# A change to a kernel

A Trainium2 kernel in raw Bass. Each change is traced through the code before it is run; then its result is given, and at the end why.

## The inputs

The reference program's inputs, by name, type and shape:

~~~text
r_x: int32 [2048, 24]
L0_rec_emb: float32 [24001, 32]
L0_rec_se_w1: float32 [3, 24]
L0_rec_se_w2: float32 [24, 3]
L0_rec_bl_W: float32 [276, 32, 32]
L0_rec_bl_b: float32 [276, 32]
L0_rec_w1: float32 [17664, 64]
L0_rec_b1: float32 [64]
L0_rec_g1: float32 [64]
L0_rec_be1: float32 [64]
L0_rec_w2: float32 [64, 32]
L0_rec_b2: float32 [32]
L0_rec_g2: float32 [32]
L0_rec_be2: float32 [32]
L0_rec_w3: float32 [32, 1]
L0_rec_b3: float32 [1]
~~~

## The kernel

This version passes the check below. Lines that stand in the diff are not repeated here, as marked.

~~~python
from contextlib import ExitStack
import concourse.bass as bass
from concourse import mybir
F32 = mybir.dt.float32
F32R = mybir.dt.float32r
I32 = mybir.dt.int32
ALU = mybir.AluOpType
ACT = mybir.ActivationFunctionType
PARTS = 128
# ... lines 10 to 17 stand in the diff
    nb = F // FIELDS_PER_BLOCK
    first = [i * F - i * (i + 1) // 2 for i in range(F)]
# ... lines 20 to 41 stand in the diff
    groups, placed, tiles = plan_groups(F)
    M1, M2 = w1.shape[1], w3.shape[0]
    R = se_w1.shape[0]
    pair_weights = np.zeros((E, 4 * tiles, E), bl_W.dtype)
    mlp_weights = np.zeros((4, E, len(groups), 2, M1), w1.dtype)
    biases = np.zeros((4, E, len(groups)), bl_b.dtype)
    w1_of_pair = w1.reshape(2, -1, E, M1)
    for p, tile, q, g in placed:
        pair_weights[:, 4 * tile + q, :] = bl_W[p]
        mlp_weights[q, :, g, :, :] = w1_of_pair[:, p].transpose(1, 0, 2)
        biases[q, :, g] = bl_b[p]
    down = np.repeat(se_w1.T.reshape(-1, 4, R).transpose(1, 0, 2), E, axis=0)
    up = np.zeros((4, E, F * E), se_w2.dtype)
    up[:, 0:R, :] = np.repeat(se_w2.T, E, axis=1)
    vectors1 = np.zeros((PARTS, 3), b1.dtype)
    vectors1[0:M1] = np.stack([b1, g1, be1], axis=1)
    vectors2 = np.zeros((M2, 5), b2.dtype)
    vectors2[:, 0:4] = np.stack([b2, g2, be2, w3[:, 0]], axis=1)
    vectors2[0, 4] = b3[0]
    return {"pair_weights": pair_weights.reshape(E, -1), "mlp_weights": mlp_weights.reshape(PARTS, -1),
            "biases": biases.reshape(PARTS, -1), "down": down.reshape(PARTS, -1), "up": up.reshape(PARTS, -1),
            "vectors1": vectors1, "vectors2": vectors2}
def build(nc, x, emb, w2, pair_weights, mlp_weights, biases, down, up, vectors1, vectors2, out):
    B, F = x.shape
    rows, E = emb.shape
    vocab = (rows - 1) // F
    M1, M2 = w2.shape
    NB = F // FIELDS_PER_BLOCK
    R = down.shape[1] // NB
    NCH = B // CB
    TB = CB // PARTS
# ... lines 73 to 86 stand in the diff
        def ps(name, shape, dt=F32):
            return ctx.enter_context(nc.psum_tensor(name, shape, dt))
        def sem(name):
            return ctx.enter_context(nc.semaphore(name))
        pairW = sb("pairW", [PARTS, NT * PARTS], F32R)
        mlpW = sb("mlpW", [PARTS, NG, 2, M1])
        pair_bias = sb("pair_bias", [PARTS, NG])
        gate_down = sb("gate_down", [PARTS, NB, R])
        gate_up = sb("gate_up", [PARTS, F * E], F32R)
        ident = sb("ident", [PARTS, PARTS])
        fold = sb("fold", [PARTS, M1])
        w2s = sb("w2s", [M1, M2])
        vec1 = sb("vec1", [PARTS, 3])
        vec2 = sb("vec2", [M2, 5])
        w3s, b3s = vec2[:, 3:4], vec2[0:1, 4:5]
        EV_COLS = 2 * NB * CB
        work = sb("work", [PARTS, EV_COLS + B + Q_SLOTS * 2 * CB])
        raw = work[:, 0:NT * PARTS]
        EV = work[:, 0:EV_COLS].rearrange("p (s j b) -> p s j b", s=2, j=NB)
        H = work[:, EV_COLS:EV_COLS + B]
        Q = work[:, EV_COLS + B:EV_COLS + B + Q_SLOTS * 2 * CB].rearrange("p (k s b) -> p k s b", k=Q_SLOTS, s=2)
        EVnext = sb("EVnext", [PARTS, 2, NB, CB])
        HL = sb("HL", [PARTS, 2, 2, 2, CB], F32R)
        stack = sb("stack", [PARTS, STACK_SLOTS, 2, CB], F32R)
        nat = sb("nat", [PARTS, TB, F * E])
        a_stack = sb("a_stack", [PARTS, CB], F32R)
        up_raw = EVnext[:, 1, :, :].rearrange("p j b -> p (j b)")[:, 0:F * E]
        xs = sb("xs", [PARTS, B // PARTS, F], I32)
        field_base = sb("field_base", [PARTS, TB, F], I32)
        idx = sb("idx", [PARTS, TB, F], I32)
        stats1 = sb("stats1", [M1, NCH, 6])
        stats2 = sb("stats2", [M2, NCH, 6])
        bn = sb("bn", [M1, 2, 8])
        act1 = nat[0:M1, :, :].rearrange("p t c -> p (t c)")[:, 0:B]
# ... lines 121 to 130 stand in the diff
                 "stat2 norm2 sd2 act2_done out_lin prob_done stored").split()
        S = {n: sem(n) for n in names}
        (x_in, base_done, idx_done, idx_seen, ident_clear, ident_done, fold_ready, a_clear, up_in, hi_up, up_ready,
         down_in, hi_w, pairW_ready, mlpW_in, bias_in, vectors_in, t_done, en_ready, z_done, a_ready, a_split, b_done, vn_ready,
         hi_ready, lo_ready, y_done, q_done, q_free, acc_free, folded, stat1, norm1, sd1, act1_done, lin2_done,
         lin2_ready, stat2, norm2, sd2, act2_done, out_lin, prob_done, stored) = [S[n] for n in names]
        w_in = [sem(f"w_in{k}") for k in range(W_PIECES)]
        gathered = [sem(f"gathered{J}") for J in range(NB)]
        ev_in = [sem(f"ev_in{J}") for J in range(NB)]
        stack_in = [sem(f"stack_in{s}") for s in range(STACK_SLOTS)]
        def stack_landed(i, n):
            return (n * per_slot[slot_of[i]] + users.index(i) // STACK_SLOTS + 1) * 64
        W_COLS = NT * PARTS // W_PIECES
        xv = x.rearrange("(t p) f -> p t f", p=PARTS)
        block = ctx.enter_context(nc.Block())
        @block.sync
        def _(sp):
            sp.dma_start(xs[:], xv).then_inc(x_in, 16)
            sp.dma_start(up_raw, up).then_inc(up_in, 16)
            for k in range(W_PIECES):
                for q in range(4):
                    sp.dma_start(raw[q * E:(q + 1) * E, k * W_COLS:(k + 1) * W_COLS],
                                 pair_weights[:, k * W_COLS:(k + 1) * W_COLS]).then_inc(w_in[k], 16)
            sp.dma_start(gate_down[:].rearrange("p j r -> p (j r)"), down).then_inc(down_in, 16)
            sp.dma_start(pair_bias[:], biases).then_inc(bias_in, 16)
            mlpW_rows = mlpW[:].rearrange("p g a m -> p (g a m)")
            for k in range(MLP_PIECES):
                cols = slice(k * NG * 2 * M1 // MLP_PIECES, (k + 1) * NG * 2 * M1 // MLP_PIECES)
                sp.dma_start(mlpW_rows[:, cols], mlp_weights[:, cols]).then_inc(mlpW_in, 16)
            sp.dma_start(vec1[:], vectors1).then_inc(vectors_in, 16)
            sp.dma_start(vec2[:], vectors2).then_inc(vectors_in, 16)
            sp.dma_start(w2s[:], w2).then_inc(vectors_in, 16)
            def value(v):
                return v if isinstance(v, int) else sp.to_reg(v)
            def swap(J, n):
                landed = value(n * 32 + 16)
                split = value(n * (2 * NB) + 2 * J + 2)
                read = value(n * NG + (last_full_of_block[J] or 0) + 1)
                sp.wait_ge(ev_in[J], landed)
                if J >= 1:
                    sp.wait_ge(lo_ready, split)
                if last_full_of_block[J] is not None:
                    sp.wait_ge(q_done, read)
# ... lines 174 to 180 stand in the diff
                        sp.wait_ge(q_done, read)
                    sp.dma_start(EV[:, :, J, :], EVnext[:, :, J, :]).then_inc(ev_in[J], 16)
                def build_stack(i):
                    I, r, slot = i // 4, i % 4, slot_of[i]
                    split = value(n * (2 * NB) + 2 * I + 2)
                    sharing = users[slot::STACK_SLOTS]
                    k = sharing.index(i)
                    if k:
                        through = value(n * NG + last_of_field[sharing[k - 1]] + 1)
                    elif not is_first:
                        through = value((n - 1) * NG + last_of_field[sharing[-1]] + 1)
                    sp.wait_ge(lo_ready, split)
                    if k or not is_first:
                        sp.wait_ge(y_done, through)
                    for q in range(4):
                        sp.dma_start(stack[q * E:(q + 1) * E, slot, :, :].bitcast(F32),
# ... lines 197 to 216 stand in the diff
        @block.gpsimd
        def _(pool):
            nc.gpsimd.iota(field_base[:], pattern=[[0, TB], [vocab, F]], base=0, channel_multiplier=0
                           ).then_inc(base_done, 1)
            pool.wait_ge(ident_clear, 1)
            nc.gpsimd.affine_select(out=ident[:], in_=ident[:], compare_op=ALU.not_equal, fill=1.0, base=0,
                                    pattern=[[-1, PARTS]], channel_multiplier=1).then_inc(ident_done, 1)
            pool.wait_ge(base_done, 1)
            pool.wait_ge(x_in, 16)
            def gather(n, is_first):
# ... lines 227 to 233 stand in the diff
                pool.sem_inc(idx_seen, 1)
                for J in range(NB):
                    for t in range(TB):
                        for f in range(FIELDS_PER_BLOCK * J, FIELDS_PER_BLOCK * (J + 1)):
                            nc.gpsimd.indirect_dma_start(
                                nat[:, t, f * E:(f + 1) * E], None, emb,
                                bass.IndirectOffsetOnAxis(ap=idx[:, t, f:f + 1], axis=0)).then_inc(gathered[J], 16)
# ... lines 241 to 331 stand in the diff
            pe.wait_ge(vectors_in, 16 * 3)
            for n in range(NCH):
                nc.tensor.matmul(banks[n][0:M1, :], fold[:], H[:, n * CB:(n + 1) * CB],
                                 start=True, stop=True).then_inc(folded, 1)
            for n in range(NCH):
                pe.wait_ge(act1_done, n + 1)
                nc.tensor.matmul(banks[n][0:M2, :], w2s[:], act1[:, n * CB:(n + 1) * CB],
                                 start=True, stop=True).then_inc(lin2_done, 1)
            for n in range(NCH):
                pe.wait_ge(act2_done, n + 1)
                nc.tensor.matmul(banks[n][0:1, :], w3s, act2[:, n * CB:(n + 1) * CB],
                                 start=True, stop=True).then_inc(out_lin, 1)
        @block.scalar
        def _(act):
            act.wait_ge(up_in, 16)
            nc.scalar.copy(gate_up[:], up_raw).then_inc(hi_up, 1)
            for k in range(W_PIECES):
# ... lines 349 to 371 stand in the diff
                    act.wait_ge(y_done, n * NG + 1)
                elif J >= 2:
                    for i in users:
# ... lines 375 to 398 stand in the diff
                            high(0, n + 1)
# ... lines 400 to 413 stand in the diff
                nc.scalar.activation(bn[0:width, layer, 3:4], bn[0:width, layer, 2:3], ACT.Sqrt).then_inc(sd, 1)
                if layer == 0:
                    act.wait_ge(norm1, 4)
                    for n in range(NCH):
                        nc.scalar.activation(act1[:, n * CB:(n + 1) * CB], banks[n][0:M1, :], ACT.Relu,
                                             scale=bn[0:M1, 0, 5:6], bias=bn[0:M1, 0, 7:8]).then_inc(act1_done, 1)
                else:
                    act.wait_ge(norm2, 4)
                    for n in range(NCH):
                        nc.scalar.activation(act2[:, n * CB:(n + 1) * CB], lin2[:, n * CB:(n + 1) * CB], ACT.Relu,
                                             scale=bn[0:M2, 1, 5:6], bias=bn[0:M2, 1, 7:8]).then_inc(act2_done, 1)
            for n in range(NCH):
                act.wait_ge(out_lin, n + 1)
                nc.scalar.activation(probs[:, n * CB:(n + 1) * CB], banks[n][0:1, :], ACT.Sigmoid, bias=b3s
                                     ).then_inc(prob_done, 1)
        @block.vector
        def _(dve):
            nc.vector.memset(ident[:], 0.0).then_inc(ident_clear, 1)
            nc.vector.memset(a_stack[:].bitcast(F32), 0.0).then_inc(a_clear, 1)
            dve.wait_ge(ident_done, 1)
            for a in range(2):
                nc.vector.tensor_copy(fold[a * M1:(a + 1) * M1, :], ident[a * M1:(a + 1) * M1, a * M1:(a + 1) * M1]
                                      ).then_inc(fold_ready, 1)
            dve.wait_ge(hi_up, 1)
            for q in (1, 3):
                rows = gate_up[q * E:(q + 1) * E, :]
                nc.vector.tensor_tensor(rows, up_raw[q * E:(q + 1) * E, :], rows.bitcast(F32), ALU.subtract
                                        ).then_inc(up_ready, 1)
            for k in range(W_PIECES):
                dve.wait_ge(hi_w, k + 1)
                cols = pairW[2 * E:4 * E, k * W_COLS:(k + 1) * W_COLS]
                nc.vector.tensor_tensor(cols, raw[2 * E:4 * E, k * W_COLS:(k + 1) * W_COLS], cols.bitcast(F32),
                                        ALU.subtract).then_inc(pairW_ready, 1)
            def split_hidden(n):
                dve.wait_ge(a_ready, n + 1)
# ... lines 449 to 458 stand in the diff
                for s in range(2):
# ... lines 460 to 495 stand in the diff
                    (stat1, sd1, norm1, stats1, vec1, M1), (stat2, sd2, norm2, stats2, vec2, M2))):
                for n in range(NCH):
                    if layer == 0:
                        dve.wait_ge(folded, n + 1)
                        nc.vector.bn_stats(stats[:, n, :], banks[n][0:M1, :]).then_inc(stat, 1)
                    else:
                        dve.wait_ge(lin2_done, n + 1)
                        nc.vector.tensor_scalar(lin2[:, n * CB:(n + 1) * CB], banks[n][0:M2, :], vec2[:, 0:1], None,
                                                ALU.add).then_inc(lin2_ready, 1)
                        dve.wait_ge(lin2_ready, n + 1)
                        nc.vector.bn_stats(stats[:, n, :], lin2[:, n * CB:(n + 1) * CB]).then_inc(stat, 1)
                col = [bn[0:width, layer, k:k + 1] for k in range(8)]
                dve.wait_ge(stat, NCH)
                nc.vector.bn_aggr(bn[0:width, layer, 0:2], stats[:].rearrange("p n k -> p (n k)")).then_inc(stat, 1)
                dve.wait_ge(stat, NCH + 1)
                nc.vector.tensor_scalar(col[2], col[1], BN_EPS, None, ALU.add).then_inc(stat, 1)
                dve.wait_ge(sd, 1)
                nc.vector.reciprocal(col[4], col[3]).then_inc(norm, 1)
                dve.wait_ge(norm, 1)
                nc.vector.tensor_tensor(col[5], col[4], vec[0:width, 1:2], ALU.mult).then_inc(norm, 1)
                dve.wait_ge(norm, 2)
                nc.vector.tensor_tensor(col[6], col[5], col[0], ALU.mult).then_inc(norm, 1)
                dve.wait_ge(norm, 3)
                nc.vector.tensor_tensor(col[7], vec[0:width, 2:3], col[6], ALU.subtract).then_inc(norm, 1)
_PLACED = ["pair_weights", "mlp_weights", "biases", "down", "up", "vectors1", "vectors2"]
def kernel(**inputs):
    import numpy as np
    import concourse.bacc as bacc
    from concourse.bass_utils import run_bass_kernel_spmd
    nc = bacc.Bacc("TRN2", target_bir_lowering=False, num_devices=1)
    given = {name.removeprefix("L0_rec_"): np.asarray(a) for name, a in inputs.items()}
    F, E = given["r_x"].shape[1], given["emb"].shape[1]
    placed = lay_out(F, E, *[given[n] for n in ("bl_W", "bl_b", "w1", "se_w1", "se_w2", "b1", "g1", "be1",
                                                "b2", "g2", "be2", "w3", "b3")])
    arrays, args = {}, []
    for name, a in [("x", given["r_x"]), ("emb", given["emb"]), ("w2", given["w2"])] + [(n, placed[n]) for n in _PLACED]:
        a = np.ascontiguousarray(a)
        arrays[f"in_{name}"] = a
        args.append(nc.dram_tensor(f"in_{name}", a.shape, mybir.dt.from_np(a.dtype), kind="ExternalInput").ap())
    out = nc.dram_tensor("out_prob", (arrays["in_x"].shape[0],), F32, kind="ExternalOutput").ap()
    build(nc, *args, out)
    r = run_bass_kernel_spmd(nc, [arrays], core_ids=[0])
    return r.results[0]["out_prob"]
~~~

## The check

Each version is built for the chip and then run in the instruction-level simulator with its race detector on. The run must end, and the outputs must be finite and agree with the reference within bounds. A version can fail by a data race, a semaphore race, a deadlock, NaN or inf, wrong values, a read of memory that it has not written, or a refusal by the build. The simulator fills memory that was never written with NaN and refuses most reads of bytes that still belong to an earlier tile. The race detector takes semaphore waits and drains, with what follows from them, as order. Queue order serves between TensorE's matmuls and transposes, except in the row-tile case below; on another engine it does not order a compute instruction's write after an earlier compute instruction's read, whatever the distance. It also counts as data races, when nothing orders them, two engines on one PSUM bank and 32-partition quadrant, reads included; two matmuls from different row tiles of one tiling mode into one bank and quadrant; and two Pool instructions in which different Q7 cores both read or both write the same 16 partitions, the cores being counted from each operand's start partition. A wait on an engine's compute instruction covers its earlier compute instructions. Most reads of SBUF or PSUM bytes last written under another tensor's name are refused, padding included.

## Change 1, to the kernel above

~~~diff
--- before.py
+++ after.py
@@ -10,8 +10,15 @@
 FIELDS_PER_BLOCK = 4
 STACK_SLOTS = 6
 Q_SLOTS = 3
+Y_SLOTS = 3
 W_PIECES = 4
 MLP_PIECES = 2
+ROWS_AT, ROWS_APART = 56, 1
+HIDDEN_AT = 62
+GATES_AT, GATES_APART = 64, 1
+FIRST_SPLIT_AT = 66
+SPLIT_AT = {3: 1, 14: 2, 28: 3, 43: 4, 58: 5}
+HIGH_LEAD = 1
 CB = 512
 BN_EPS = 1e-5
 def plan_groups(F):
@@ -20,22 +27,29 @@
     def pair(i, j):
         return first[i] + j - i - 1
     groups, placed, tiles = [], [], 0
+    def full_groups(i):
+        nonlocal tiles
+        for J in range(i // 4 + 1, nb):
+            for q in range(4):
+                placed.append((pair(i, 4 * J + q), tiles, q, len(groups)))
+            groups.append((J, [(i, tiles)], True))
+            tiles += 1
     for I in range(nb):
         i0, i1, i2, i3 = range(4 * I, 4 * I + 4)
-        for i in (i0, i1, i3, i2):
-            for J in range(I + 1, nb):
-                for q in range(4):
-                    placed.append((pair(i, 4 * J + q), tiles, q, len(groups)))
-                groups.append((J, [(i, tiles)], True))
-                tiles += 1
+        full_groups(i0)
+        full_groups(i1)
+        x_at = len(groups)
+        groups.append((I, [(i0, tiles), (i1, tiles + 1)], False))
+        first_tile, tiles = tiles, tiles + 4
+        full_groups(i2)
+        y_at = len(groups)
+        groups.append((I, [(i1, first_tile + 2), (i2, first_tile + 3)], False))
+        full_groups(i3)
         for q, j in ((1, i1), (2, i2), (3, i3)):
-            placed.append((pair(i0, j), tiles, q, len(groups)))
-        placed.append((pair(i1, i3), tiles + 1, 0, len(groups)))
-        groups.append((I, [(i0, tiles), (i1, tiles + 1)], False))
-        placed.append((pair(i1, i2), tiles + 2, 2, len(groups)))
-        placed.append((pair(i2, i3), tiles + 3, 3, len(groups)))
-        groups.append((I, [(i1, tiles + 2), (i2, tiles + 3)], False))
-        tiles += 4
+            placed.append((pair(i0, j), first_tile, q, x_at))
+        placed.append((pair(i1, i3), first_tile + 1, 0, x_at))
+        placed.append((pair(i1, i2), first_tile + 2, 2, y_at))
+        placed.append((pair(i2, i3), first_tile + 3, 3, y_at))
     return groups, placed, tiles
 def lay_out(F, E, bl_W, bl_b, w1, se_w1, se_w2, b1, g1, be1, b2, g2, be2, w3, b3):
     import numpy as np
@@ -73,14 +87,22 @@
     assert E * FIELDS_PER_BLOCK == PARTS and M1 == 64 and B % CB == 0
     groups, _, NT = plan_groups(F)
     NG = len(groups)
-    users = list(dict.fromkeys(i for _, parts, _ in groups for i, _ in parts))
+    NPAIR = NB // 2
+    plain_steps = [("group", g) for g in range(NG)]
+    full_steps = []
+    for g in range(NG):
+        full_steps += [("rows", k) for k in range(NPAIR) if g == ROWS_AT + k * ROWS_APART]
+        full_steps += [("gates", k) for k in range(NPAIR) if g == GATES_AT + k * GATES_APART]
+        full_steps.append(("group", g))
+    assert len(full_steps) % Y_SLOTS == 0 and NG % Y_SLOTS == 0 and NG % Q_SLOTS == 0
+    users = sorted({i for _, parts, _ in groups for i, _ in parts})
     slot_of = {i: k % STACK_SLOTS for k, i in enumerate(users)}
     per_slot = [len(users[s::STACK_SLOTS]) for s in range(STACK_SLOTS)]
     last_of_field = {i: max(g for g, (_, parts, _) in enumerate(groups) if i in [a for a, _ in parts]) for i in users}
     last_full_of_block = {J: max([g for g, (b, _, f) in enumerate(groups) if b == J and f], default=None)
                           for J in range(NB)}
     last_of_block = {J: max(g for g, (b, _, _) in enumerate(groups) if b == J) for J in range(NB)}
-    first_of_block = {I: min(g for g, (_, parts, _) in enumerate(groups) if parts[0][0] // 4 == I) for I in range(NB)}
+    first_of_field = {i: min(g for g, (_, parts, _) in enumerate(groups) if i in [a for a, _ in parts]) for i in users}
     with ExitStack() as ctx:
         def sb(name, shape, dt=F32):
             return ctx.enter_context(nc.sbuf_tensor(name, shape, dt))
@@ -121,10 +143,9 @@
         lin2 = EVnext[0:M2].rearrange("p s j b -> p (s j b)")[:, 0:B]
         act2 = EVnext[0:M2].rearrange("p s j b -> p (s j b)")[:, B:2 * B]
         probs = EVnext[0:1].rearrange("p s j b -> p (s j b)")[:, 2 * B:3 * B]
-        Y = [ps(f"Y{k}", [PARTS, 2, CB]) for k in range(2)]
+        Y = [ps(f"Y{k}", [PARTS, 2, CB]) for k in range(Y_SLOTS)]
         acc = ps("acc", [PARTS, CB])
-        T = [ps(f"T{k}", [PARTS, CB]) for k in range(2)]
-        gate = ps("gate", [PARTS, CB])
+        gate = ps("gate", [PARTS, CB])[0:R, :]
         names = ("x_in base_done idx_done idx_seen ident_clear ident_done fold_ready a_clear up_in hi_up up_ready "
                  "down_in hi_w pairW_ready mlpW_in bias_in vectors_in t_done en_ready z_done a_ready a_split b_done vn_ready "
                  "hi_ready lo_ready y_done q_done q_free acc_free folded stat1 norm1 sd1 act1_done lin2_done lin2_ready "
@@ -174,7 +195,7 @@
                 sp.dma_start(EV[0:E, :, J, :], EV[3 * E:4 * E, :, J, :]).then_inc(ev_in[J], 16)
             def feed(n, is_first):
                 def take(J):
-                    made = value(n * NB + J + 1)
+                    made = value(n * NPAIR + J // 2 + 1)
                     read = value((n - 1) * NG + last_of_block[J] + 1)
                     sp.wait_ge(vn_ready, made)
                     if not is_first:
@@ -197,20 +218,24 @@
                                      HL[r * E:(r + 1) * E, I % 2, :, q % 2, :].bitcast(F32)).then_inc(stack_in[slot], 16)
                 if is_first:
                     sp.wait_ge(pairW_ready, W_PIECES)
+                build_stack(users[0])
                 take(1)
-                build_stack(users[0])
+                if not is_first:
+                    swap(NB - 1, n - 1)
                 for J in range(2, NB):
                     take(J)
                 build_stack(users[1])
                 take(0)
                 swap(0, n)
-                for k, i in enumerate(users[2:]):
-                    if k % 4 == 0 and i > 4:
-                        swap(i // 4, n)
-                    build_stack(i)
+                later = [(last_of_field[users[k - STACK_SLOTS]] if k >= STACK_SLOTS else 0, build_stack, (i,))
+                         for k, i in enumerate(users) if k >= 2]
+                later += [(last_full_of_block[J], swap, (J, n)) for J in range(1, NB - 1)]
+                for _, move, which in sorted(later, key=lambda m: m[0]):
+                    move(*which)
             feed(0, True)
             with sp.Fori(1, NCH) as n:
                 feed(n, False)
+            swap(NB - 1, NCH - 1)
             sp.wait_ge(prob_done, NCH)
             sp.dma_start(out.rearrange("(o b) -> o b", o=1), probs).then_inc(stored, 16)
             sp.wait_ge(stored, 16)
@@ -227,7 +252,7 @@
                 if not is_first:
                     for J in range(NB):
                         pool.wait_ge(gathered[J], n * (16 * FIELDS_PER_BLOCK * TB))
-                    pool.wait_ge(t_done, n * NB)
+                    pool.wait_ge(t_done, n * NPAIR)
                 nc.gpsimd.tensor_tensor(idx[:], xs[:, bass.ds(n * TB, TB), :], field_base[:], ALU.add
                                         ).then_inc(idx_done, 1)
                 pool.wait_ge(idx_done, n + 1)
@@ -241,91 +266,92 @@
             gather(0, True)
             with pool.Fori(1, NCH) as n:
                 gather(n, False)
-        PREP_T = 47
-        PREP_Z = 49
-        PREP_B = 55
-        PREP_S = 67
-        SPLIT_AT = {3: 1, 20: 2, 38: 3, 47: 4, 63: 5}
         @block.tensor
         def _(pe):
-            def transpose_block(J, n, is_first):
-                pe.wait_ge(gathered[J], (n + 1) * (16 * FIELDS_PER_BLOCK * TB))
-                if J >= 2:
-                    pe.wait_ge(en_ready, n * NB + J - 1)
-                elif not is_first:
-                    pe.wait_ge(vn_ready, n * NB + J - 1)
-                for t in range(TB):
-                    mm = nc.tensor.transpose(T[J % 2][:, t * PARTS:(t + 1) * PARTS],
-                                             nat[:, t, J * PARTS:(J + 1) * PARTS], ident[:])
+            def fill_rows(k, slot, n):
+                for J in (2 * k, 2 * k + 1):
+                    pe.wait_ge(gathered[J], (n + 1) * (16 * FIELDS_PER_BLOCK * TB))
+                    for t in range(TB):
+                        mm = nc.tensor.transpose(Y[slot][:, J % 2, t * PARTS:(t + 1) * PARTS],
+                                                 nat[:, t, J * PARTS:(J + 1) * PARTS], ident[:])
                 mm.then_inc(t_done, 1)
-            def gate_hidden(J, n, is_first):
-                pe.wait_ge(en_ready, n * NB + J + 1)
-                if J == 0 and not is_first:
+            def gate_hidden(k, n, is_first):
+                pe.wait_ge(en_ready, n * NPAIR + k + 1)
+                if k == 0 and not is_first:
                     pe.wait_ge(a_ready, n)
-                mm = nc.tensor.matmul(gate[0:R, :], gate_down[:, J, :], EVnext[:, 0, J, :],
-                                      start=(J == 0), stop=(J == NB - 1))
-                if J == NB - 1:
+                for J in (2 * k, 2 * k + 1):
+                    mm = nc.tensor.matmul(gate, gate_down[:, J, :], EVnext[:, 0, J, :],
+                                          start=(J == 0), stop=(J == NB - 1))
+                if k == NPAIR - 1:
                     mm.then_inc(z_done, 1)
-            def gate_block(J, n):
-                if J == 0:
+            def fill_gates(k, slot, n):
+                if k == 0:
                     pe.wait_ge(a_split, 2 * n + 2)
-                if J >= 2:
-                    pe.wait_ge(vn_ready, n * NB + J - 1)
-                nc.tensor.matmul(T[J % 2][:], gate_up[:, J * PARTS:(J + 1) * PARTS], a_stack[:],
-                                 start=True, stop=True).then_inc(b_done, 1)
-            def products(g, n, is_first=False):
+                for J in (2 * k, 2 * k + 1):
+                    mm = nc.tensor.matmul(Y[slot][:, J % 2, :], gate_up[:, J * PARTS:(J + 1) * PARTS], a_stack[:],
+                                          start=True, stop=True)
+                mm.then_inc(b_done, 1)
+            def fill_products(g, slot, n):
                 _, parts, _ = groups[g]
                 for i, _ in parts:
-                    pe.wait_ge(stack_in[slot_of[i]], stack_landed(i, n))
-                if not is_first:
-                    pe.wait_ge(q_done, n * NG + g - 1)
+                    if g == first_of_field[i]:
+                        pe.wait_ge(stack_in[slot_of[i]], stack_landed(i, n))
                 for s in range(2):
                     for k, (i, tile) in enumerate(parts):
-                        mm = nc.tensor.matmul(Y[g % 2][:, s, :], pairW[:, tile * PARTS:(tile + 1) * PARTS],
+                        mm = nc.tensor.matmul(Y[slot][:, s, :], pairW[:, tile * PARTS:(tile + 1) * PARTS],
                                               stack[:, slot_of[i], s, :],
                                               start=(k == 0), stop=(k == len(parts) - 1))
                 mm.then_inc(y_done, 1)
             def contract(g, n):
-                pe.wait_ge(q_done, n * NG + g + 1)
                 if g == 0:
                     pe.wait_ge(acc_free, n + 1)
                 for s in range(2):
                     mm = nc.tensor.matmul(acc[s * M1:(s + 1) * M1, :], mlpW[:, g, s, :], Q[:, g % Q_SLOTS, s, :],
                                           start=(g == 0), stop=(g == NG - 1))
                 mm.then_inc(q_free, 1)
-            def chunk(n, prepare):
-                for g in range(NG):
-                    if g + 2 < NG:
-                        products(g + 2, n)
+            def chunk(n, steps, prepare):
+                for c, (kind, k) in enumerate(steps):
+                    if kind == "group":
+                        pe.wait_ge(q_done, n * NG + k + 1)
+                    elif kind == "rows":
+                        pe.wait_ge(en_ready, (n + 1) * NPAIR + k + 1)
+                    else:
+                        pe.wait_ge(vn_ready, (n + 1) * NPAIR + k + 1)
+                    slot, ahead = c % Y_SLOTS, c + Y_SLOTS
+                    if ahead < len(steps):
+                        kind_ahead, k_ahead = steps[ahead]
+                        if kind_ahead == "group":
+                            fill_products(k_ahead, slot, n)
+                        elif kind_ahead == "rows":
+                            fill_rows(k_ahead, slot, n + 1)
+                        else:
+                            fill_gates(k_ahead, slot, n + 1)
                     elif prepare:
-                        products(g + 2 - NG, n + 1)
-                    contract(g, n)
-                    if prepare:
-                        if PREP_T <= g < PREP_T + NB:
-                            transpose_block(g - PREP_T, n + 1, False)
-                        if PREP_Z <= g < PREP_Z + NB:
-                            gate_hidden(g - PREP_Z, n + 1, False)
-                        if PREP_B <= g < PREP_B + NB:
-                            gate_block(g - PREP_B, n + 1)
+                        fill_products(ahead - len(steps), slot, n + 1)
+                    if kind == "group":
+                        contract(k, n)
+                    elif kind == "rows":
+                        gate_hidden(k, n + 1, False)
             pe.sem_inc(q_free, Q_SLOTS)
             pe.sem_inc(acc_free, 1)
             pe.wait_ge(ident_done, 1)
             pe.wait_ge(down_in, 16)
-            for J in range(NB):
-                transpose_block(J, 0, True)
-                if J:
-                    gate_hidden(J - 1, 0, True)
-            gate_hidden(NB - 1, 0, True)
+            for k in range(NPAIR):
+                fill_rows(k, k, 0)
+                if k:
+                    gate_hidden(k - 1, 0, True)
+            gate_hidden(NPAIR - 1, 0, True)
             pe.wait_ge(up_ready, 2)
-            for J in range(NB):
-                gate_block(J, 0)
+            for k in range(NPAIR):
+                fill_gates(k, k, 0)
             pe.wait_ge(pairW_ready, W_PIECES)
+            for k in range(NPAIR):
+                pe.wait_ge(vn_ready, k + 1)
+                fill_products(k, k, 0)
             pe.wait_ge(mlpW_in, 16 * MLP_PIECES)
-            products(0, 0, True)
-            products(1, 0, True)
             with pe.Fori(0, NCH - 1) as n:
-                chunk(n, True)
-            chunk(NCH - 1, False)
+                chunk(n, full_steps, True)
+            chunk(NCH - 1, plain_steps, False)
             banks = [Y[n // 2][:, n % 2, :] for n in range(NCH)]
             pe.wait_ge(acc_free, NCH + 1)
             pe.wait_ge(fold_ready, 2)
@@ -349,23 +375,24 @@
                 act.wait_ge(w_in[k], 16 * 4)
                 nc.scalar.copy(pairW[:, k * W_COLS:(k + 1) * W_COLS], raw[:, k * W_COLS:(k + 1) * W_COLS]
                                ).then_inc(hi_w, 1)
-            def en(J, n, is_first):
-                act.wait_ge(t_done, n * NB + J + 1)
+            def take_rows(k, slot, n, is_first):
+                act.wait_ge(t_done, n * NPAIR + k + 1)
                 if not is_first:
-                    act.wait_ge(ev_in[J], n * 32 - 16)
-                    if J == 0:
+                    for J in (2 * k, 2 * k + 1):
+                        act.wait_ge(ev_in[J], n * 32 - 16)
+                    if k == 0:
                         act.wait_ge(lo_ready, (n - 1) * (2 * NB) + 2)
-                nc.scalar.copy(EVnext[:, 0, J, :], T[J % 2][:]).then_inc(en_ready, 1)
+                nc.scalar.copy(EVnext[:, 0, 2 * k:2 * k + 2, :], Y[slot][:]).then_inc(en_ready, 1)
             def hidden(n, is_first):
                 act.wait_ge(z_done, n + 1)
                 if is_first:
                     act.wait_ge(pairW_ready, W_PIECES)
                     act.wait_ge(a_clear, 1)
                 else:
-                    act.wait_ge(b_done, n * NB)
+                    act.wait_ge(b_done, n * NPAIR)
                 for q in range(2):
-                    nc.scalar.activation(a_stack[q * E:q * E + R, :], gate[0:R, :], ACT.Relu, scale=1.0 / E)
-                nc.scalar.activation(H[0:R, bass.ds(n * CB, CB)], gate[0:R, :], ACT.Relu, scale=1.0 / E
+                    nc.scalar.activation(a_stack[q * E:q * E + R, :], gate, ACT.Relu, scale=1.0 / E)
+                nc.scalar.activation(H[0:R, bass.ds(n * CB, CB)], gate, ACT.Relu, scale=1.0 / E
                                      ).then_inc(a_ready, 1)
             def high(J, n):
                 if J == 1:
@@ -375,24 +402,25 @@
                         if i // 4 == J - 2:
                             act.wait_ge(stack_in[slot_of[i]], stack_landed(i, n))
                 if J == 0:
-                    act.wait_ge(en_ready, n * NB + J + 1)
+                    act.wait_ge(en_ready, n * NPAIR + 1)
                     nc.scalar.copy(HL[:, J % 2, 0, 0, :], EVnext[:, 0, J, :]).then_inc(hi_ready, 1)
-                    act.wait_ge(vn_ready, n * NB + J + 1)
+                    act.wait_ge(vn_ready, n * NPAIR + 1)
                     nc.scalar.copy(HL[:, J % 2, 1, 0, :], EVnext[:, 1, J, :]).then_inc(hi_ready, 1)
                 else:
                     act.wait_ge(ev_in[J], n * 32 + 16)
                     for s in range(2):
                         nc.scalar.copy(HL[:, J % 2, s, 0, :], EV[:, s, J, :]).then_inc(hi_ready, 1)
-            def chunk(n, prepare):
-                for g in range(NG):
-                    if g in SPLIT_AT:
-                        high(SPLIT_AT[g], n)
-                    if prepare:
-                        if PREP_T <= g < PREP_T + NB:
-                            en(g - PREP_T, n + 1, False)
-                        if g == PREP_Z + NB:
+            def chunk(n, steps, prepare):
+                for c, (kind, k) in enumerate(steps):
+                    if kind == "rows":
+                        take_rows(k, c % Y_SLOTS, n + 1, False)
+                    elif kind == "group":
+                        for split, J in SPLIT_AT.items():
+                            if k == max(0, split - HIGH_LEAD):
+                                high(J, n)
+                        if prepare and k == HIDDEN_AT:
                             hidden(n + 1, False)
-                        if g == PREP_S:
+                        if prepare and k == FIRST_SPLIT_AT:
                             for i in users:
                                 if i // 4 == NB - 2:
                                     act.wait_ge(stack_in[slot_of[i]], stack_landed(i, n))
@@ -400,14 +428,14 @@
                 act.wait_ge(q_free, n * NG + NG + Q_SLOTS)
                 nc.scalar.activation(H[:, bass.ds(n * CB, CB)], acc[:], ACT.Identity, bias=vec1[:, 0:1]
                                      ).then_inc(acc_free, 1)
-            for J in range(NB):
-                en(J, 0, True)
+            for k in range(NPAIR):
+                take_rows(k, k, 0, True)
             hidden(0, True)
             high(0, 0)
             act.wait_ge(vectors_in, 16 * 3)
             with act.Fori(0, NCH - 1) as n:
-                chunk(n, True)
-            chunk(NCH - 1, False)
+                chunk(n, full_steps, True)
+            chunk(NCH - 1, plain_steps, False)
             banks = [Y[n // 2][:, n % 2, :] for n in range(NCH)]
             for layer, (stat, sd, width) in enumerate(((stat1, sd1, M1), (stat2, sd2, M2))):
                 act.wait_ge(stat, NCH + 2)
@@ -449,10 +477,10 @@
                 for q in (2, 3):
                     nc.vector.tensor_tensor(a_stack[q * E:q * E + R, :], H[0:R, bass.ds(n * CB, CB)],
                                             a_stack[0:R, :].bitcast(F32), ALU.subtract).then_inc(a_split, 1)
-            def v(J, n):
-                dve.wait_ge(b_done, n * NB + J + 1)
-                nc.vector.scalar_tensor_tensor(out=EVnext[:, 1, J, :], in0=T[J % 2][:], scalar=0.0,
-                                               in1=EVnext[:, 0, J, :], op0=ALU.max, op1=ALU.mult
+            def gate_blocks(k, slot, n):
+                dve.wait_ge(b_done, n * NPAIR + k + 1)
+                nc.vector.scalar_tensor_tensor(out=EVnext[:, 1, 2 * k:2 * k + 2, :], in0=Y[slot][:], scalar=0.0,
+                                               in1=EVnext[:, 0, 2 * k:2 * k + 2, :], op0=ALU.max, op1=ALU.mult
                                                ).then_inc(vn_ready, 1)
             def low(J, n):
                 whole = EVnext if J == 0 else EV
@@ -460,36 +488,37 @@
                     dve.wait_ge(hi_ready, n * (2 * NB) + 2 * J + s + 1)
                     nc.vector.tensor_tensor(HL[:, J % 2, s, 1, :], whole[:, s, J, :],
                                             HL[:, J % 2, s, 0, :].bitcast(F32), ALU.subtract).then_inc(lo_ready, 1)
-            def multiply(g, n):
+            def multiply(g, slot, n):
                 J, _, full = groups[g]
                 if full and g == min(k for k, (b, _, f) in enumerate(groups) if b == J and f):
                     dve.wait_ge(ev_in[J], n * 32 + 16)
-                elif not full and g == last_of_block[J] - 1:
+                elif not full and g < last_of_block[J]:
                     dve.wait_ge(ev_in[J], n * 32 + 32)
                 dve.wait_ge(y_done, n * NG + g + 1)
                 dve.wait_ge(q_free, n * NG + g + 1)
-                nc.vector.scalar_tensor_tensor(out=Q[:, g % Q_SLOTS, :, :], in0=Y[g % 2][:], scalar=pair_bias[:, g:g + 1],
+                nc.vector.scalar_tensor_tensor(out=Q[:, g % Q_SLOTS, :, :], in0=Y[slot][:], scalar=pair_bias[:, g:g + 1],
                                                in1=EV[:, :, J, :], op0=ALU.add, op1=ALU.mult).then_inc(q_done, 1)
-            def chunk(n, prepare):
-                for g in range(NG):
-                    if g in SPLIT_AT:
-                        low(SPLIT_AT[g], n)
-                    multiply(g, n)
-                    if prepare:
-                        if g == PREP_B - 1:
+            def chunk(n, steps, prepare):
+                for c, (kind, k) in enumerate(steps):
+                    if kind == "gates":
+                        gate_blocks(k, c % Y_SLOTS, n + 1)
+                    elif kind == "group":
+                        if k in SPLIT_AT:
+                            low(SPLIT_AT[k], n)
+                        if prepare and k == HIDDEN_AT:
                             split_hidden(n + 1)
-                        if PREP_B < g <= PREP_B + NB:
-                            v(g - PREP_B - 1, n + 1)
-                        if g == PREP_S:
+                        if prepare and k == FIRST_SPLIT_AT:
                             low(0, n + 1)
+                        multiply(k, c % Y_SLOTS, n)
             split_hidden(0)
-            for J in range(NB):
-                v(J, 0)
-            low(0, 0)
+            for k in range(NPAIR):
+                gate_blocks(k, k, 0)
+                if k == 0:
+                    low(0, 0)
             dve.wait_ge(bias_in, 16)
             with dve.Fori(0, NCH - 1) as n:
-                chunk(n, True)
-            chunk(NCH - 1, False)
+                chunk(n, full_steps, True)
+            chunk(NCH - 1, plain_steps, False)
             banks = [Y[n // 2][:, n % 2, :] for n in range(NCH)]
             dve.wait_ge(vectors_in, 16 * 3)
             for layer, (stat, sd, norm, stats, vec, width) in enumerate((
~~~

### Trace

1. The diff, hunk by hunk.
 - Constants: `Y_SLOTS = 3`, `ROWS_AT`, `GATES_AT`, `HIDDEN_AT`, `FIRST_SPLIT_AT`, a new `SPLIT_AT`, `HIGH_LEAD`.
 - `plan_groups`: order per block is i0, i1, X, i2, Y, i3; tile numbers follow.
 - Setup: step lists, `users` sorted, `first_of_field` in place of `first_of_block`.
 - PSUM: three Y tensors, no T; `gate` becomes the AP `[0:R, :]`.
 - SP: `vn_ready` counted per pair; `build_stack(users[0])` first; `swap(NB - 1)` moved to the next feed; moves sorted.
 - Pool: `t_done` per pair.
 - PE: rows, gates and products rotate through Y; waits moved into `chunk`.
 - ACT: `take_rows`, earlier `high`, b_done per pair.
 - DVE: `gate_blocks` over two blocks, new slots.

2. Sizes. `SPLIT_AT` covers J=1..5 and J=0 is separate, so NB=6, F=24, NPAIR=3. Groups: 22+18+14+10+6+2 = 72. Full steps: 78. Both 78 and 72 divide by 3, so the asserts hold. NT = 60+24 = 84. The four-count in `act.wait_ge(norm1, 4)` belongs to the normalisation; `banks` over `Y[n // 2]` needed NCH ≤ 4 before and still fits. PSUM: Y takes 3×2 banks, acc one, gate one: exactly 8.

3. Layout. Block 0 gives full i0 0-4, i1 5-9, X=10, i2 11-15, Y=16, i3 17-21. Block 1: X=30, Y=35, i3 36-39. Block 2: 40-53, X=46, Y=50. Block 3: 54-63, X=58, Y=61. Block 4: 64-69, X=66, Y=68. Block 5: 70, 71. X uses tiles first_tile and +1, with q=1..3 from i0 and q=0 from (i1,i3); Y uses +2 and +3. `placed` names the same tiles and the same x_at, y_at. Host and device agree, and unused q rows hold zero weight and bias.

4. Slot rotation. At step c PE waits for the consumer of c, then fills c+3 in `c % Y_SLOTS`. Rows sit at c=56, 58, 60 (slots 2, 1, 0); gates at 67, 69, 71 (slots 1, 0, 2). Is a slot overwritten while read? Group steps wait `q_done`, rows `en_ready`, gates `vn_ready`, each for the very reader of that slot. At c=75..77 the fill is groups 0..2 of the next chunk in slots 0..2, where the next chunk reads them. The prologue agrees: `gate_hidden` waits all three `en_ready` before `fill_gates`, and `vn_ready, k + 1` precedes `fill_products`. No bank has two engines at once.

5. ACT and DVE operands. `EVnext[:, 0, 2 * k:2 * k + 2, :]` is [128,2,512], as is `Y[slot][:]`; J%2 picks the half. The Trainium skill's advanced-details page says that one instruction may read several PSUM banks on trn2. `gate_blocks` has one PSUM input and one SBUF input, which is legal on VectorE.

6. EVnext reuse. Can `take_rows` overwrite bytes still being moved? It waits `ev_in[J]` ≥ 32n−16, so the previous take has landed, for both J. For block 0 it also waits `lo_ready`, which follows both `high(0)` and `low(0)`. PE's gate matmuls are covered because ACT waited `z_done` in `hidden`. `gate_blocks` writes half 1 after b_done, which follows en_ready through PE. In the prologue up_raw is read under `hi_up` and `up_ready`, both before b_done. Closed.

7. Gate and a_stack. gate_hidden k=0 waits `a_ready` n. `hidden(n)` waits `b_done, n * NPAIR`, all earlier gates; PE had waited `a_split` before those, so DVE's reads of a_stack are over too. Pool waits `t_done, n * NPAIR`, all transposes of nat. Counts match one increment per pair.

8. Stacks. Users are 0..22; slot = i%6. Field 6 replaces 0 after `y_done` past 10; field 12 replaces 6 past 35; field 18 replaces 12 past 58. Does waiting for landing only at `first_of_field` suffice? Later groups of a field follow on PE. X=70 is the first for 20 and 21, and Y=71 for 22; each waits. A later build waits for the y_done of the slot's last use, so counts on `stack_in` cannot mix.

9. SP order: 2,3,4,5 | 6(10) 7(16) 8(16) swap1(17) 9(21) 10(30) 11(35) 12(35) swap2(36) 13 14 15 16 swap3(51) 17 18 19 20 swap4(62) 21(63) 22(66). Can PE wait for a stack behind an unsatisfiable move? When PE waits to fill g, contracts to g−4 are done, so q_free lets DVE reach g−1. Field 9 (first 43) follows swap1 (q_done 18); field 13 (56) follows swap2 (37); field 17 (65) follows swap3 (52); field 21 (70) follows swap4 (63). X groups 30, 46, 58, 66 come after their swaps' causes. `lo_ready` for block 5 comes from DVE at 58, before field 20 at 70. No cycle.

10. The deferred swap. `swap(NB - 1, n - 1)` sits behind `build_stack(users[0])` and `take(1)`. Group 70 needs this swap. Does anything before it need group 70? build 0 wants lo_ready from `low(0, n+1)` at DVE group 66 and y_done 69, filled at step 71. take(1) wants gates 0, at step 67, and q_done 36. The swap wants q_done 70, that is group 69. PE at step 75 needs stack 0, already free. All come earlier. take(5) after it waits q_done 72, which implies the swap landed because DVE waited 32n+32 at X. After the loop `swap(NB - 1, NCH - 1)` serves the last chunk.

11. The tail of a full chunk. PE at group 61 fills gates 0 and waits a_split; DVE supplies it at 62 before `multiply`, from a_ready. ACT's `hidden` at 62 wants z_done from step c=60, which wants rows 2 on ACT earlier. ACT's `high(5)` between rows 1 and rows 2 wants stacks 12..15; the latest, 15, needs y_done 51. `high(0, n+1)` at 66 wants stacks 16..19 (y_done ≤ 62) and vn_ready from gates 0. Closed.

12. HL reuse. high(2) at 13 waits fields 0..3, high(3) at 27 waits 4..7, high(4) at 42 waits 8..11. high(1) waits `y_done, n * NG + 1`, which follows PE's waits for 20..22 of the chunk before. DVE's `low` follows hi_ready. hi_ready and lo_ready still rise in J order, with J=0 of the next chunk after J=5.

13. EV. `take` waits q_done past Y of the block; swap waits the last full group and the split. `g < last_of_block[J]` selects X, the first group after the swap. Block 0 has no full group, and `swap(0)` waits ev_in for its own take.

14. EV over raw: build 0 before `take(1)` writes only stack, and `pairW_ready` still comes first. `contract` lost its q_done wait, but `chunk` waits the same value in that step. The epilogue's banks are Y0 and Y1, after `acc_free, NCH + 1`.

15. Weighing: no fault was found. The riskiest access is the refill of Y after rows and gates, closed by `pe.wait_ge(en_ready, (n + 1) * NPAIR + k + 1)` and its vn_ready twin; the riskiest order is the late swap, closed in step 10. The forecast is a pass.

Verdict before the run: it passes the check (chance of passing: 88 in 100).

### Result

The version passed the check.

## Why change 1 passed

A near version failed with a data race:

~~~text
RaceCondition: Single-core race (core 0)
READ(work) without proper synchronization with prior op WRITE(work) that updates ev_in5 to 32, but this READ only waited on ev_in5 >= 16. The prior op is SDMA packets on HWDGE queue of SP (qSPDynamicHW) engines 0,1,2,3,4,5,6,7,8,9,10,11,12,13,14,15 (#133 on engine 0).
Prior Instruction I-283 :  SP DMACopy wait:S[q_done]>=R[SP_tmp_278] out=[dt.float32@work_set+2560:[[11264, 32], [3072, 2], [1, 512]]] in=[dt.float32@work_set+1083904:[[11264, 32], [3072, 2], [1, 512]]] queue=qSPDynamicHW mode=Copy oob_is_err=True cce_op=AluOpType.bypass single_packet=False ant_dge_precooked=False  update:S[ev_in5]+=16
[cut]
~~~

From that version to this one:

~~~diff
--- before.py
+++ after.py
@@ -39,22 +39,16 @@
         full_groups(i0)
         full_groups(i1)
-        x_group = (I, [(i0, tiles), (i1, tiles + 1)], False)
-        y_group = (I, [(i1, tiles + 2), (i2, tiles + 3)], False)
         x_at = len(groups)
-        tiles += 4
-        if I < nb - 1:
-            groups.append(x_group)
-            full_groups(i2)
-            y_at = len(groups)
-            groups.append(y_group)
-            full_groups(i3)
-        else:
-            x_at, y_at = x_at + 1, x_at
-            groups += [y_group, x_group]
+        groups.append((I, [(i0, tiles), (i1, tiles + 1)], False))
+        first_tile, tiles = tiles, tiles + 4
+        full_groups(i2)
+        y_at = len(groups)
+        groups.append((I, [(i1, first_tile + 2), (i2, first_tile + 3)], False))
+        full_groups(i3)
         for q, j in ((1, i1), (2, i2), (3, i3)):
-            placed.append((pair(i0, j), x_group[1][0][1], q, x_at))
-        placed.append((pair(i1, i3), x_group[1][1][1], 0, x_at))
-        placed.append((pair(i1, i2), y_group[1][0][1], 2, y_at))
-        placed.append((pair(i2, i3), y_group[1][1][1], 3, y_at))
+            placed.append((pair(i0, j), first_tile, q, x_at))
+        placed.append((pair(i1, i3), first_tile + 1, 0, x_at))
+        placed.append((pair(i1, i2), first_tile + 2, 2, y_at))
+        placed.append((pair(i2, i3), first_tile + 3, 3, y_at))
     return groups, placed, tiles
 def lay_out(F, E, bl_W, bl_b, w1, se_w1, se_w2, b1, g1, be1, b2, g2, be2, w3, b3):
@@ -110,6 +104,4 @@
     last_of_block = {J: max(g for g, (b, _, _) in enumerate(groups) if b == J) for J in range(NB)}
     first_of_field = {i: min(g for g, (_, parts, _) in enumerate(groups) if i in [a for a, _ in parts]) for i in users}
-    swapped_groups = {J: next(g for g, (b, parts, f) in enumerate(groups) if b == J and not f and parts[0][0] % 4 == 0)
-                      for J in range(NB)}
     with ExitStack() as ctx:
         def sb(name, shape, dt=F32):
@@ -501,5 +493,5 @@
                 if full and g == min(k for k, (b, _, f) in enumerate(groups) if b == J and f):
                     dve.wait_ge(ev_in[J], n * 32 + 16)
-                elif g == swapped_groups[J]:
+                elif not full and g < last_of_block[J]:
                     dve.wait_ge(ev_in[J], n * 32 + 32)
                 dve.wait_ge(y_done, n * NG + g + 1)
~~~

The place most easily broken is the DVE read of `EV[:, :, J, :]` while SP's `swap` rewrites rows `EV[0:E, :, J, :]`. For block 5 that swap is issued only after `q_done` shows group 69 finished, so group 70 could run beside it. What holds is the pairing of group order and wait: X is 70 and Y is 71, and `elif not full and g < last_of_block[J]` makes 70, the first diagonal group, wait `n * 32 + 32`. Y then follows on DVE with that wait already taken.

In the near version the last block puts Y at 70 and X at 71, yet waits for 32 only at `swapped_groups[J]`, which is X. Group 70's multiply had then seen only `ev_in5` ≥ 16. The message names the write: I-283, an SP copy of 32 partitions waiting on `q_done` and raising `ev_in5` to 32, which is `swap(5)`. The part shown does not name the reader; likely it is group 70's `scalar_tensor_tensor`.

Rule, from the message: a read after a DMA write needs a wait covering that DMA's increment, where no other wait or drain orders the two, as here; the DMA skill page likewise gives the full completion count as the ordering. By the code, Y's weights and bias are zero in the swapped rows, so its values would probably survive; not run.

On a chip. No chip run of this version is shown, and a pass in the simulator leaves that open.

The trace in hindsight. The forecast was right. Step 13 decided it, with "`g < last_of_block[J]` selects X, the first group after the swap", and step 10 showed that the late swap cannot block group 70. Recounted: 72 groups, 78 full steps, X=70 and Y=71 in block 5, the swap after `q_done` 70, 8 PSUM banks. The result settles the slot rotation, the HL and stack reuse and the absence of a cycle for the simulator. `swap`, `take` and `split_hidden`, on which steps 7, 11 and 13 rest, are printed in full between the kernel and the diff.

To carry over. When groups are reordered around an in-place DMA, check that the first group in program order reading the rewritten rows carries the wait for that DMA's count, even if its weights there are zero.
